# A change to a kernel

A Trainium2 kernel in raw Bass. Each change is traced through the code before it is run; then its result is given, and at the end why.

## The inputs

From the reference program:

~~~python
kernel_name = 'mk_decoder_postln_d1_seqx_r8_bb0b5a'
~~~

The reference program's inputs, by name, type and shape:

~~~text
x: float32 [16, 128, 128]
ctx_1024: float32 [16, 128, 128]
L0_attn_Wq: float32 [128, 128]
L0_attn_bq: float32 [128]
L0_attn_Wk: float32 [128, 128]
L0_attn_bk: float32 [128]
L0_attn_Wv: float32 [128, 128]
L0_attn_bv: float32 [128]
L0_attn_Wo: float32 [128, 128]
L0_attn_bo: float32 [128]
L0_attn_Weq: float32 [128, 128]
L0_attn_beq: float32 [128]
L0_attn_Wek: float32 [128, 128]
L0_attn_bek: float32 [128]
L0_attn_amp_w: float32 [16, 128]
L0_attn_amp_b: float32 [16]
L0_attn_ph_w: float32 [16, 128]
L0_attn_ph_b: float32 [16]
L0_attn_mix_w: float32 [16, 8, 8]
L0_attn_mix_b: float32 [16, 8]
L0_attn_ln_g: float32 [128]
L0_attn_ln_b: float32 [128]
L0_xattn_Wq: float32 [128, 128]
L0_xattn_bq: float32 [128]
L0_xattn_Wk: float32 [128, 128]
L0_xattn_bk: float32 [128]
L0_xattn_Wv: float32 [128, 128]
L0_xattn_bv: float32 [128]
L0_xattn_Wo: float32 [128, 128]
L0_xattn_bo: float32 [128]
L0_ffn_gate_w: float32 [16, 128]
L0_ffn_w1: float32 [16, 128, 64]
L0_ffn_w3: float32 [16, 128, 64]
L0_ffn_w2: float32 [16, 64, 128]
~~~

## The kernel

This version passes the check below. Parts that the changes do not touch are left out, as marked.

~~~python
import math
from contextlib import ExitStack
import concourse.bass as bass
from concourse import mybir
F32 = mybir.dt.float32
BF16 = mybir.dt.bfloat16
U8 = mybir.dt.uint8
ACT = mybir.ActivationFunctionType
ALU = mybir.AluOpType
AX = mybir.AxisListType
NB = 16
S = 128
D = 128
H = 16
HD = D // H
NE = 16
INTER = 64
# ... lines 18 to 23 left out
GH = 4
NG = H // GH
# ... lines 26 to 29 left out
KC = NE * INTER // 128
# ... lines 31 to 36 left out
        self.pair, self.par = pair, par
        self.n = pair * 2 + par
    def back(self, lag):
        p = self.par - lag
        return Batch(self.pair + p // 2, p % 2)
# ... lines 42 to 44 left out
class Batch2(Batch):
    def __init__(self, quad, k):
        super().__init__(quad * 2 + k // 2, k % 2)
        self.quad, self.buf = quad, k
    def back(self, lag):
        k = self.buf - lag
        return Batch2(self.quad + k // 4, k % 4)
def slot_batch(n):
    return Batch2(n // 4, n % 4)
def unit_back(b, g, lag):
    q = g - lag
    return b.back(-(q // NG)), q % NG
def build(nc, a, k, out):
    with ExitStack() as ctx:
# ... lines 59 to 62 left out
        ident = sb("ident", [128, 128])
# ... lines 64 to 67 left out
        sel_f = sb("sel_f", [128, KC, 128])
        sel = sb("sel", [128, KC, 128], BF16)
# ... lines 70 to 79 left out
        wo_t = sb("wo_t", [128, D])
        xw_t = sb("xw_t", [128, 4, D])
# ... lines 82 to 89 left out
        bv2 = sb("bv2", [128, D])
        bo2 = sb("bo2", [128, D])
        x_tok = sb("x_tok", [128, NB, D])
        c_tok = sb("c_tok", [128, NB, D])
        x_t = sb("x_t", [128, NB * S])
# ... lines 95 to 98 left out
        v2_all = sb("v2_all", [128, NB, D])
# ... lines 100 to 105 left out
        w1 = sb("w1", [128, NE * INTER])
        w3 = sb("w3", [128, NE * INTER])
        w2 = sb("w2", [128, KC, D])
        pf = sb("pf", [128, 2, 2, S])
        rest = sb("rest", [128, 2, 2, S])
# ... lines 111 to 131 left out
        res = sb("res", [128, D])
# ... lines 133 to 152 left out
        x1 = x_tok
        x2 = c_tok
        bank = [ctx.enter_context(nc.psum_tensor(f"bank{i}", [128, 512], F32)) for i in range(8)]
# ... lines 156 to 164 left out
        in_c = sem("in_c")
        in_ffn = sem("in_ffn")
        pool_const = sem("pool_const")
        pe_set = sem("pe_set")
        dve_set = sem("dve_set")
        act_set = sem("act_set")
# ... lines 171 to 209 left out
        L1, L2 = Layer(1, slice(0, 2), 1), Layer(2, slice(0, 1), 1)
        zeroed = [sem("zeroed0"), sem("zeroed1"), sem("zeroed2")]
        TAIL1, TAIL2 = 7, 5
        turn1 = sem("turn1")
        turn1_ev = sem("turn1_ev")
        x1_out = sem("x1_out")
        v2_mm = sem("v2_mm")
        v2_ready = sem("v2_ready")
# ... lines 218 to 232 left out
        ftail = sem("ftail")
        fst = sem("fst")
# ... lines 235 to 246 stand in the diff
        def _(sp):
            sp.dma_start(ident[:], k["ident"]).then_inc(in_const, 16)
            def load_x(c, done):
                sp.dma_start(x_tok[:, 4 * c:4 * c + 4, :],
# ... lines 251 to 253 left out
            for i, n in enumerate(names):
                sp.dma_start(wn[:, i, :], a[n]).then_inc(in_qk if i < 4 else in_w, 16)
                if i == 3:
                    load_x(0, in_x0)
            for c in range(1, 4):
                load_x(c, in_x)
# ... lines 260 to 271 stand in the diff
                    sp.dma_start(scr1[bass.ds(b.n, 1)].rearrange("b a c p u t -> p (b a c) u t"),
                                 parts[b.par][:].rearrange("p a c u t -> p (a c) u t")).then_inc(L.spilled[b.par], 16)
                else:
                    sp.dma_start(scr2[bass.ds(b.n, 1)].rearrange("b a c p t -> p (b a c) t"),
                                 parts[b.par][:, :, :, 0, :].rearrange("p a c t -> p (a c) t")
                                 ).then_inc(L.spilled[b.par], 16)
            def stack(L, b):
                sp.wait_ge(L.spilled[b.par], b.pair * L.spill_step + L.spill_step)
                if L is L1:
                    if not isinstance(b.n, int) or b.n >= 2:
                        sp.wait_ge(L.scores, NG * b.n - NG)
                    stacked = L.stacked[b.par]
                else:
                    if not isinstance(b.n, int) or b.n >= 4:
                        sp.wait_ge(L.shifted, NG * b.n - 3 * NG)
                    else:
                        sp.wait_ge(L1.scores, NG * NB - (NG if b.n == 0 else 0))
# ... lines 289 to 304 left out
            def pair1(p):
                for par in range(2):
                    b = Batch(p, par)
                    if b.back(-1).live:
                        spill(L1, b.back(-1))
                    if isinstance(p, int) and p == 0:
                        sp.wait_ge(zeroed[par], 1)
# ... lines 312 to 317 stand in the diff
            def quad2(q):
                for i4 in range(4):
                    b = Batch2(q, i4)
# ... lines 321 to 323 left out
            spill(L2, Batch2(0, 0))
# ... lines 325 to 328 left out
            with sp.Fori(0, NCH) as c:
                sp.wait_ge(ftail, c * FT + FT)
                sp.dma_start(out[bass.ds(c * 4, 4)].rearrange("b t d -> t b d"), fout[:]).then_inc(stored, 16)
            sp.wait_ge(stored, 16 * NCH)
        @block.gpsimd
        def _(pool):
            def rows(dst, src):
                n = src.shape[0]
                pool.dma_start(dst, src.unsqueeze(0).broadcast_to([128, n])).then_inc(in_rows, 16)
            for r, n in enumerate(("L0_attn_bq", "L0_attn_beq", "L0_attn_bk", "L0_attn_bek", "L0_xattn_bq",
                                   "L0_xattn_bk", "L0_attn_bv")):
                pool.dma_start(bias_rows[r:r + 1, :], a[n].unsqueeze(0)).then_inc(in_bias, 16)
# ... lines 341 to 354 left out
            def remainder(L, b):
                pool.wait_ge(L.high, b.n + 1)
                if not isinstance(b.n, int) or b.n >= 1:
                    pool.wait_ge(L.low, b.n)
                pool.tensor_tensor(rest[:, :, L.kinds, :], pf[:, :, L.kinds, :], parts[b.par][:, :, 0, L.kinds, :],
                                   ALU.subtract).then_inc(L.rest, 1)
            def lowest(L, b):
                pool.wait_ge(L.mid, b.n + 1)
                with nc.allow_low_precision(reason="the third of three parts"):
                    pool.tensor_tensor(parts[b.par][:, :, 2, L.kinds, :], rest[:, :, L.kinds, :],
                                       parts[b.par][:, :, 1, L.kinds, :], ALU.subtract).then_inc(L.low, 1)
# ... lines 366 to 386 left out
            def inverse_root(b, which, step):
# ... lines 388 to 398 left out
            def slot1(p, par):
# ... lines 400 to 410 left out
            def pair1(p):
                for par in range(2):
                    slot1(p, par)
# ... lines 414 to 421 left out
            pool.tensor_tensor(xb_all[:], x_tok[:], bo1[:].unsqueeze(1).broadcast_to([128, NB, D]),
                               ALU.add).then_inc(pool_set, 1)
            pool.tensor_tensor(xl_all[:], x_tok[:], ln_b[:].unsqueeze(1).broadcast_to([128, NB, D]),
                               ALU.add).then_inc(pool_set, 1)
            slot1(0, 1)
            pair1(1)
# ... lines 428 to 448 stand in the diff
                    pool.wait_ge(v2_ready, 4)
                else:
                    pool.wait_ge(L2.pv, NG * b.n - NG)
                pool.tensor_copy(vmix[b.par][:, :, 0, :],
                                 v2_all[:, bass.ds(b.n, 1), :].rearrange("p b (h f) -> p (b h) f", f=HD)
                                 ).then_inc(L2.v_ready, 1)
            def slot2(b):
                if b.back(5).live:
                    power(L2, b.back(5), 0, 4, 1, TAIL2)
                if b.back(-3).live:
                    remainder(L2, b.back(-3))
                if b.back(1).live:
# ... lines 461 to 470 stand in the diff
            slot2(slot_batch(4))
            with pool.Fori(1, 3) as q:
                for i4 in range(1, 5):
                    slot2(Batch2(q, 0).back(-i4))
            for n in range(13, NB + 5):
                slot2(slot_batch(n))
# ... lines 477 to 480 left out
        def _(pe):
            def project(L, b, decayed):
                if not isinstance(b.n, int) or b.n >= 1:
                    pe.wait_ge(L.proj_ev, b.n * 2)
                    if decayed:
                        pe.wait_ge(L.ent_ev, b.n * 2)
# ... lines 487 to 500 left out
            def score(b, g):
# ... lines 502 to 516 left out
            def subtract_max(b, g):
# ... lines 518 to 522 left out
            def turn(b, g):
# ... lines 524 to 530 left out
            def score2(b, g):
# ... lines 532 to 540 left out
            def turn_top(b):
# ... lines 542 to 550 left out
            def score_t(b, g):
# ... lines 552 to 566 left out
            def weigh(L, b, g):
# ... lines 568 to 571 left out
                else:
                    pe.wait_ge(L.exped, u + 1)
# ... lines 574 to 583 left out
            def to_tokens(L, b, steps, read):
# ... lines 585 to 587 left out
                elif L is L2:
                    pe.wait_ge(L1.tail, (NB - 1) * TAIL1 + 1)
                for g in range(NG):
                    t = pe.transpose(bank[7][:, 128 * g:128 * g + 128], pvs[:, g, :], ident[:])
                t.then_inc(L.o_tok, 1)
            def turn_out(L, b):
                pe.wait_ge(L.normed, b.n + 1)
                pe.transpose(bank[7][:, 0:128], attn_o[:], ident[:]).then_inc(L.o_t, 1)
# ... lines 596 to 646 stand in the diff
                t = pe.transpose(bank[0][:, 128 * i:128 * i + 128], wn[:, w, :], ident[:])
            t.then_inc(pe_set, 1)
            pe.wait_ge(dve_set, DV_BIAS)
            pe.transpose(bank[3][:, 128:135], bias_perm[:], ident[0:7, 0:7])
            pe.transpose(bank[3][:, 135:142], bias_rows[:], ident[0:7, 0:7]).then_inc(pe_set, 1)
            def turn_x(c):
                for j in range(4):
                    t = pe.transpose(bank[X_BANK[c]][:, 128 * j:128 * j + 128], x_tok[:, 4 * c + j, :], ident[:])
                t.then_inc(pe_set, 1)
# ... lines 656 to 658 left out
            pe.wait_ge(act_set, 1)
# ... lines 660 to 664 left out
            t.then_inc(pe_set, 1)
            for i, w in enumerate((XV, XO)):
                pe.transpose(bank[2][:, 128 * i:128 * i + 128], wn[:, w, :], ident[:])
            pe.transpose(bank[2][:, 256:304], gates_n[:], ident[0:48, 0:48]).then_inc(pe_set, 1)
            project(L1, Batch(0, 1), True)
            pe.wait_ge(dve_set, DV_MIX)
            pe.transpose(bank[3][:, 0:128], mix_bd_n[:].rearrange("p h f -> p (h f)"), ident[:]).then_inc(pe_set, 1)
            pe.wait_ge(in_x, 3 * 16)
            for c in range(1, 4):
                turn_x(c)
            pe.wait_ge(dve_set, DV_SUP)
# ... lines 676 to 687 stand in the diff
                if b >= 4:
                    pe.wait_ge(dve_set, DV_WALL + b - 3)
                pe.matmul(bank[b % 4][:, 0:VSZ], x_t[:, 128 * b:128 * b + 128], wall[:],
# ... lines 691 to 730 stand in the diff
                                  gate_t[:], start=True, stop=True)
                m.then_inc(route_mm, 1)
# ... lines 733 to 738 left out
            def route_first(n):
                if n == 12:
                    pe.wait_ge(turn1_ev, 4)
                    pe.wait_ge(L2.tail, 4 * TAIL2)
                    turn_chunk(x2, 0, 1, turn2)
                if n == 13:
                    pe.wait_ge(turn2_ev, 1)
                    pe.wait_ge(L2.tail, 8 * TAIL2)
                    turn_chunk(x2, 1, 1, turn2)
# ... lines 748 to 751 left out
                    turn_shares(0, 1)
            slot1(0, 1)
# ... lines 754 to 772 stand in the diff
            for n in range(12, NB + 3):
                slot2(slot_batch(n))
                route_first(n)
            pe.wait_ge(L2.exped, NG * NB)
            pe.wait_ge(L2.pv_ev, NB)
            pe.wait_ge(route_ev, 1)
            pe.wait_ge(in_ffn, 4 * 16)
# ... lines 780 to 835 left out
        def _(act):
# ... lines 837 to 841 left out
            def take_projection(L, b, decayed):
# ... lines 843 to 852 left out
            def high(L, b, decayed):
                act.wait_ge(L.proj_ev, b.n * 2 + 2)
                if decayed:
                    act.wait_ge(L.ent_ev, b.n * 2 + 2)
                if not isinstance(b.n, int) or b.n >= 2:
                    act.wait_ge(L.spilled[b.par], b.pair * L.spill_step)
                act.copy(parts[b.par][:, :, 0, L.kinds, :], pf[:, :, L.kinds, :]).then_inc(L.high, 1)
            def middle(L, b):
                act.wait_ge(L.rest, b.n + 1)
                act.copy(parts[b.par][:, :, 1, L.kinds, :], rest[:, :, L.kinds, :]).then_inc(L.mid, 1)
            def exponent(L, b, g):
# ... lines 864 to 867 left out
                act.activation(prob[g % 2][:].rearrange("p h t -> p (h t)"), bank[g % 2][:], ACT.Exp
                               ).then_inc(L.exped, 1)
            def exponent2(b, g):
# ... lines 871 to 874 left out
                else:
                    act.wait_ge(L1.turned, NG * NB)
                    act.wait_ge(L1.pv, NG * NB)
                act.activation(prob2[g][:].rearrange("p h t -> p (h t)"), bank[2 + g % 2][:], ACT.Exp
                               ).then_inc(L2.exped, 1)
            def take_top(b):
                act.wait_ge(L2.top_t, b.n + 1)
                if isinstance(b.n, int) and b.n == 0:
                    act.wait_ge(zeroed[2], 1)
                if not isinstance(b.n, int) or b.n >= 2:
                    act.wait_ge(L2.shifted, NG * b.n - NG)
                act.copy(top_t[0:H, b.par, :], bank[6][0:H, 256:256 + S // 2].bitcast(BF16)).then_inc(L2.top_t_ev, 1)
            def take_turned(L, b, g):
# ... lines 888 to 892 left out
            def take_pv(L, b):
                act.wait_ge(L.pv, b.n * NG + NG)
                if not isinstance(b.n, int) or b.n >= 1:
                    act.wait_ge(L.o_tok, b.n)
                elif L is L2:
                    act.wait_ge(L1.o_tok, NB)
                act.copy(pvs[:].rearrange("p g t -> p (g t)"), bank[4 + b.par][:]).then_inc(L.pv_ev, 1)
            def take_out(L, b):
                act.wait_ge(L.o_t, b.n + 1)
                if not isinstance(b.n, int) or b.n >= 1:
                    act.wait_ge(L.o_out, b.n)
# ... lines 904 to 948 stand in the diff
            def take_c(c):
                act.wait_ge(pe_set, PE_C + c + 1)
                act.copy(c_t[:, 512 * c:512 * c + 512], bank[C_BANK[c]][:]).then_inc(act_set, 1)
            take_x(0)
            act.wait_ge(dve_set, DV_COLS)
            for par in range(2):
                take_projection(L1, Batch(0, par), True)
                high(L1, Batch(0, par), True)
                take_x(1 + par)
# ... lines 958 to 967 stand in the diff
            act.activation(ph_t[:, 1], vsz[:, :, 2 * D + H:VSZ], ACT.Tanh).then_inc(gate_step, 1)
            act.wait_ge(gate_step, 2)
            act.activation(ph_t[:, 3], ph_t[:, 1], ACT.Abs, scale=math.pi / 2).then_inc(gate_step, 1)
# ... lines 971 to 994 stand in the diff
                         ).then_inc(route_ev, 1)
            def route_exponent(lo, hi, steps):
                act.wait_ge(route, steps)
                act.activation(rt[:, 1, lo:hi, :], rt[:, 0, lo:hi, :], ACT.Exp).then_inc(route_exp, 1)
            def route_first(n):
                if n in (12, 13):
                    take_chunk(n - 12, 1, turn2, turn2_ev)
                if n == 17:
                    take_shares(0, 1)
            slot1(0, 1)
# ... lines 1005 to 1018 stand in the diff
                    slot2(Batch2(q, i4))
            for n in range(12, NB + 3):
                slot2(slot_batch(n))
                route_first(n)
            def gate(c, kk):
                u = c * KC + kk
# ... lines 1025 to 1043 left out
        def _(dve):
# ... lines 1045 to 1053 left out
            def entangled(b):
# ... lines 1055 to 1125 left out
            def mixing_factors():
# ... lines 1127 to 1137 left out
            def pick(L, b, g):
# ... lines 1139 to 1145 left out
            def maximum(b, g):
# ... lines 1147 to 1158 left out
            def maximum2(b, g):
# ... lines 1160 to 1166 left out
            def divide(L, b):
# ... lines 1168 to 1177 left out
            def moments(L, b, which, src, steps, first):
# ... lines 1179 to 1186 left out
            def residual(L, b, steps):
                dve.wait_ge(L.o_out, b.n + 1)
                if not isinstance(b.n, int) or b.n >= 1:
                    dve.wait_ge(L.tail, b.n * steps)
                dve.tensor_tensor(res[:], bank[7][:, 128:256],
                                  xb_all[:, bass.ds(b.n, 1), :].rearrange("p b n -> p (b n)"),
                                  ALU.add).then_inc(L.tail, 1)
            def norm_out(L, b, which, src, dst, steps, need):
                dve.wait_ge(L.rstd, need)
                dve.tensor_scalar(dst[:, bass.ds(b.n, 1), :].rearrange("p b n -> p (b n)"), src,
                                  mv[:, which, 0:1], rstd[:, which:which + 1],
                                  ALU.subtract, ALU.mult).then_inc(L.tail, 1)
            def mean_var(b, which, step):
                dve.wait_ge(L1.tail, b.n * TAIL1 + step)
                carry(2)
                dve.bn_aggr(mv[:, which, :], stats[:, which, :]).then_inc(L1.tail, 1)
            def add_residual(b):
                dve.wait_ge(L1.o_out, b.n + 1)
                dve.tensor_tensor(res[:], bank[7][:, 128:256],
                                  xb_all[:, bass.ds(b.n, 1), :].rearrange("p b n -> p (b n)"),
                                  ALU.add).then_inc(L1.tail, 1)
            def res_stats(b):
                dve.wait_ge(L1.tail, b.n * TAIL1 + 1)
                dve.bn_stats(stats[:, 0, :], res[:]).then_inc(L1.tail, 1)
            def centre(b):
                dve.wait_ge(L1.tail, b.n * TAIL1 + 3)
                dve.scalar_tensor_tensor(res[:], res[:], mv[:, 0, 0:1], ln_g[:], ALU.subtract, ALU.mult
                                         ).then_inc(L1.tail, 1)
            def scale_add(b):
                dve.wait_ge(L1.tail, b.n * TAIL1 + 4)
                dve.wait_ge(L1.rstd, b.n * 2 + 1)
                dve.scalar_tensor_tensor(res2[:], res[:], rstd[:, 0:1],
                                         xl_all[:, bass.ds(b.n, 1), :].rearrange("p b n -> p (b n)"),
                                         ALU.mult, ALU.add).then_inc(L1.tail, 1)
            def res2_stats(b):
                dve.wait_ge(L1.tail, b.n * TAIL1 + 5)
                dve.bn_stats(stats[:, 1, :], res2[:]).then_inc(L1.tail, 1)
            def norm_x1(b):
                dve.wait_ge(L1.rstd, b.n * 2 + 2)
                dve.tensor_scalar(x1[:, bass.ds(b.n, 1), :].rearrange("p b n -> p (b n)"), res2[:],
                                  mv[:, 1, 0:1], rstd[:, 1:2], ALU.subtract, ALU.mult).then_inc(x1_out, 1)
            def sums_reciprocal(b):
                dve.wait_ge(L1.o_tok, b.n + 1)
                o = bank[7][:].rearrange("p (h r) -> p h r", r=32)
                dve.reciprocal(rden[:], o[:, :, HD:HD + 1].rearrange("p h r -> p (h r)")).then_inc(L1.norm_step, 1)
            def normalise(b):
                o = bank[7][:].rearrange("p (h r) -> p h r", r=32)
                dve.wait_ge(L1.norm_step, b.n + 1)
                if not isinstance(b.n, int) or b.n >= 1:
# ... lines 1236 to 1326 stand in the diff
                ins.then_inc(route, 1)
                dve.wait_ge(route, done[0])
            def route_stage(n, lo, hi, at):
                def by_expert(t):
                    return t.unsqueeze(2).broadcast_to([128, hi - lo, NE])
# ... lines 1332 to 1368 left out
                    rstep(dve.tensor_tensor(r[1], r[0], s3[:, lo:hi, 1, :], ALU.subtract))
                    rstep(dve.tensor_copy(s3[:, lo:hi, 2, :], r[1]))
# ... lines 1371 to 1387 stand in the diff
            ROUTE_AT = [(0, 5), (0, 6), (0, 7), (1, 0), (1, 2), (1, 4), (1, 5), (1, 6)]
            def glu_step(c, kk):
                u = c * KC + kk
# ... lines 1391 to 1397 left out
            def finish(c, part):
                at = c * FT
                if part == 0:
                    dve.wait_ge(down, c * KC + KC)
                    dve.tensor_tensor(fres[:], bank[6][:].rearrange("p (b n) -> p b n", b=4),
                                      x2[:, bass.ds(c * 4, 4), :], ALU.add).then_inc(ftail, 1)
# ... lines 1404 to 1411 left out
                    dve.tensor_scalar(fveps[:], fmv[:, :, 1], EPS, None, ALU.add).then_inc(ftail, 1)
# ... lines 1413 to 1439 left out
def kernel(**inputs):
# ... lines 1441 to 1446 left out
    sel = _np.zeros((128, KC, 128))
# ... lines 1448 to 1473 left out
~~~

## The check

Each version is built for the chip and then run in the instruction-level simulator with its race detector on. The run must end, and the outputs must be finite and agree with the reference within bounds. A version can fail by a data race, a semaphore race, a deadlock, NaN or inf, wrong values, a read of memory that it has not written, or a refusal by the build. The simulator fills memory that was never written with NaN and refuses most reads of bytes that still belong to an earlier tile. The race detector takes semaphore waits and drains, with what follows from them, as order. Queue order serves between TensorE's matmuls and transposes, except in the row-tile case below; on another engine it does not order a compute instruction's write after an earlier compute instruction's read, whatever the distance. It also counts as data races, when nothing orders them, two engines on one PSUM bank and 32-partition quadrant, reads included; two matmuls from different row tiles of one tiling mode into one bank and quadrant; and two Pool instructions in which different Q7 cores both read or both write the same 16 partitions, the cores being counted from each operand's start partition. A wait on an engine's compute instruction covers its earlier compute instructions. Most reads of SBUF or PSUM bytes last written under another tensor's name are refused, padding included.

## Change 1, to the kernel above

~~~diff
--- before.py
+++ after.py
@@ -235,12 +235,12 @@
         inner_g = sem("inner_g")
         frs = sem("frs")
         FT = 10
-        PE_QK, PE_BIAS, PE_W, PE_MIX, PE_SUP, PE_C, PE_VSZ = 1, 2, 5, 6, 10, 10, 14
-        PE_V2 = PE_VSZ + NB
+        PE_QK, PE_BIAS, PE_W, PE_MIX, PE_SUP, PE_VSZ, PE_C = 1, 2, 5, 6, 10, 10, 26
+        PE_V2 = PE_C + 4
         PE_X = (3, 7, 8, 9)
         DV_BIAS, DV_QK, DV_COLS, DV_MIX, DV_SUP, DV_WALL = 2, 6, 10, 11, 24, 28
         DV_END = DV_WALL + NB + 2
-        X_BANK, C_BANK, V_BANK = (4, 5, 7, 4), (5, 7, 4, 5), (2, 0, 1, 2)
+        X_BANK, C_BANK = (4, 5, 7, 4), (5, 7, 4, 5)
         RT_S3 = 27
         block = ctx.enter_context(nc.Block())
         @block.sync
@@ -260,12 +260,13 @@
             for c in range(4):
                 sp.dma_start(c_tok[:, 4 * c:4 * c + 4, :],
                              a["ctx_1024"][4 * c:4 * c + 4].rearrange("b t d -> t b d")).then_inc(in_c, 16)
-            sp.dma_start(sel_f[:], k["sel"].rearrange("p (c m) -> p c m", c=KC)).then_inc(in_ffn, 16)
-            sp.dma_start(w1[:].rearrange("p (e i) -> p e i", e=NE),
-                         a["L0_ffn_w1"].rearrange("e h i -> h e i")).then_inc(in_ffn, 16)
-            sp.dma_start(w3[:].rearrange("p (e i) -> p e i", e=NE),
-                         a["L0_ffn_w3"].rearrange("e h i -> h e i")).then_inc(in_ffn, 16)
-            sp.dma_start(w2[:], a["L0_ffn_w2"].rearrange("(c e) i h -> (e i) c h", e=2)).then_inc(in_ffn, 16)
+            def load_ffn():
+                sp.dma_start(sel_f[:], k["sel"].rearrange("p (c m) -> p c m", c=KC)).then_inc(in_ffn, 16)
+                sp.dma_start(w1[:].rearrange("p (e i) -> p e i", e=NE),
+                             a["L0_ffn_w1"].rearrange("e h i -> h e i")).then_inc(in_ffn, 16)
+                sp.dma_start(w3[:].rearrange("p (e i) -> p e i", e=NE),
+                             a["L0_ffn_w3"].rearrange("e h i -> h e i")).then_inc(in_ffn, 16)
+                sp.dma_start(w2[:], a["L0_ffn_w2"].rearrange("(c e) i h -> (e i) c h", e=2)).then_inc(in_ffn, 16)
             def spill(L, b):
                 sp.wait_ge(L.low, b.n + 1)
                 if L is L1:
@@ -312,6 +313,7 @@
                     stack(L1, b)
             spill(L1, Batch(0, 0))
             pair1(0)
+            load_ffn()
             with sp.Fori(1, NB // 2 - 1) as p:
                 pair1(p)
             pair1(NB // 2 - 1)
@@ -428,21 +430,10 @@
             with pool.Fori(2, 6) as p:
                 pair1(p)
             pair1(6)
-            pair1(7)
             def residual_bias(lo, hi):
                 pool.wait_ge(x1_out, hi)
                 pool.tensor_tensor(xb_all[:, lo:hi, :], x1[:, lo:hi, :],
                                    bo2[:].unsqueeze(1).broadcast_to([128, hi - lo, D]), ALU.add).then_inc(xb2, 1)
-            pool.wait_ge(L1.low, NB)
-            remainder(L2, Batch2(0, 0))
-            lowest(L2, Batch2(0, 0))
-            residual_bias(0, 8)
-            pair1(8)
-            for i4 in (1, 2):
-                remainder(L2, Batch2(0, i4))
-                lowest(L2, Batch2(0, i4))
-            residual_bias(8, 12)
-            slot1(9, 0)
             def values2(b):
                 if isinstance(b.n, int) and b.n < 2:
                     pool.wait_ge(L1.pv, NG * NB)
@@ -461,10 +452,23 @@
                     values2(b.back(1))
                 if b.back(-3).live:
                     lowest(L2, b.back(-3))
+            def first_parts2(k):
+                remainder(L2, Batch2(0, k))
+                lowest(L2, Batch2(0, k))
+            slot1(7, 0)
+            pool.wait_ge(L1.low, NB)
+            first_parts2(0)
+            slot1(7, 1)
+            residual_bias(0, 8)
+            first_parts2(1)
+            slot1(8, 0)
+            first_parts2(2)
+            slot1(8, 1)
             slot2(slot_batch(0))
-            inverse_root(Batch(NB // 2 - 1, 1), 0, 3)
+            slot1(9, 0)
             slot2(slot_batch(1))
-            inverse_root(Batch(NB // 2 - 1, 1), 1, 7)
+            residual_bias(8, 12)
+            slot1(9, 1)
             slot2(slot_batch(2))
             residual_bias(12, NB)
             slot2(slot_batch(3))
@@ -596,51 +600,54 @@
             def out_product(L, b, w):
                 pe.wait_ge(L.o_t_ev, b.n + 1)
                 pe.matmul(bank[7][:, 128:256], attn_ot[:], w, start=True, stop=True).then_inc(L.o_out, 1)
+            def unit1(bb, g):
+                if g == 2 and bb.back(-3).live:
+                    project(L1, bb.back(-3), True)
+                b = bb.back(1)
+                if b.live:
+                    score(b, g)
+                for lag, stage in ((1, subtract_max), (2, turn)):
+                    ub, ug = unit_back(b, g, lag)
+                    if ub.live:
+                        stage(ub, ug)
+                ub, ug = unit_back(b, g, 3)
+                if ub.live:
+                    weigh(L1, ub, ug)
+                if g == 3 and bb.back(2).live:
+                    to_tokens(L1, bb.back(2), TAIL1, 1)
+                if g == 1 and bb.back(3).live:
+                    turn_out(L1, bb.back(3))
+                if g == 2 and bb.back(3).live:
+                    out_product(L1, bb.back(3), wo_t[:])
             def slot1(p, par):
-                bb = Batch(p, par)
                 for g in range(NG):
-                    if g == 2 and bb.back(-3).live:
-                        project(L1, bb.back(-3), True)
-                    b = bb.back(1)
-                    if b.live:
-                        score(b, g)
-                    for lag, stage in ((1, subtract_max), (2, turn)):
-                        ub, ug = unit_back(b, g, lag)
-                        if ub.live:
-                            stage(ub, ug)
-                    ub, ug = unit_back(b, g, 3)
-                    if ub.live:
-                        weigh(L1, ub, ug)
-                    if g == 3 and bb.back(2).live:
-                        to_tokens(L1, bb.back(2), TAIL1, 1)
-                    if g == 1 and bb.back(3).live:
-                        turn_out(L1, bb.back(3))
-                    if g == 2 and bb.back(3).live:
-                        out_product(L1, bb.back(3), wo_t[:])
+                    unit1(Batch(p, par), g)
             def pair1(p):
                 for par in range(2):
                     slot1(p, par)
+            def unit2(bb, g):
+                if g == 0 and bb.back(-3).live:
+                    project(L2, bb.back(-3), False)
+                sb_, sg_ = unit_back(bb.back(1), g, -2)
+                if sb_.live:
+                    score2(sb_, sg_)
+                tb = bb.back(2)
+                if tb.live:
+                    score_t(tb, g)
+                wb, wg = unit_back(tb, g, 2)
+                if wb.live:
+                    weigh(L2, wb, wg)
+                if g == 1 and bb.back(4).live:
+                    turn_out(L2, bb.back(4))
+                if g == 2 and bb.back(4).live:
+                    out_product(L2, bb.back(4), xw_t[:, 3, :])
+                if g == 2 and bb.back(1).live:
+                    turn_top(bb.back(1))
+                if g == 3 and bb.back(3).live:
+                    to_tokens(L2, bb.back(3), TAIL2, 1)
             def slot2(bb):
                 for g in range(NG):
-                    if g == 0 and bb.back(-3).live:
-                        project(L2, bb.back(-3), False)
-                    sb_, sg_ = unit_back(bb.back(1), g, -2)
-                    if sb_.live:
-                        score2(sb_, sg_)
-                    tb = bb.back(2)
-                    if tb.live:
-                        score_t(tb, g)
-                    wb, wg = unit_back(tb, g, 2)
-                    if wb.live:
-                        weigh(L2, wb, wg)
-                    if g == 1 and bb.back(4).live:
-                        turn_out(L2, bb.back(4))
-                    if g == 2 and bb.back(4).live:
-                        out_product(L2, bb.back(4), xw_t[:, 3, :])
-                    if g == 2 and bb.back(1).live:
-                        turn_top(bb.back(1))
-                    if g == 3 and bb.back(3).live:
-                        to_tokens(L2, bb.back(3), TAIL2, 1)
+                    unit2(bb, g)
             pe.wait_ge(in_const, 16)
             pe.wait_ge(in_qk, 4 * 16)
             for i, w in enumerate((WQ, WEQ, WK, WEK)):
@@ -676,12 +683,6 @@
             pe.matmul(bank[0][:, 0:128], wn[:, WV, :], mix_bd[:], start=True, stop=True)
             pe.matmul(bank[0][:, 128:256], bv_cols[:], mix_bd[:], start=True, stop=True).then_inc(pe_set, 1)
             project(L1, Batch(1, 0), True)
-            pe.wait_ge(in_c, 4 * 16)
-            for c in range(4):
-                pe.wait_ge(act_set, c + 2)
-                for j in range(4):
-                    t = pe.transpose(bank[C_BANK[c]][:, 128 * j:128 * j + 128], c_tok[:, 4 * c + j, :], ident[:])
-                t.then_inc(pe_set, 1)
             pe.wait_ge(dve_set, DV_WALL)
             pe.wait_ge(act_set, 4)
             for b in range(NB):
@@ -691,40 +692,46 @@
                           start=True, stop=True).then_inc(pe_set, 1)
                 if b == 7:
                     project(L1, Batch(1, 1), True)
+            pe.wait_ge(in_c, 4 * 16)
+            for c in range(4):
+                pe.wait_ge(act_set, c + 2)
+                for j in range(4):
+                    t = pe.transpose(bank[C_BANK[c]][:, 128 * j:128 * j + 128], c_tok[:, 4 * c + j, :], ident[:])
+                t.then_inc(pe_set, 1)
             pe.wait_ge(dve_set, DV_END)
             pe.wait_ge(act_set, 8)
             def turn_chunk(x, c, to, done):
                 for j in range(4):
                     t = pe.transpose(bank[to][:, 128 * j:128 * j + 128], x[:, 4 * c + j, :], ident[:])
                 t.then_inc(done, 1)
-            def project_first():
-                pe.wait_ge(L1.proj_ev, 2 * NB)
-                pe.wait_ge(L1.ent_ev, 2 * NB)
-                for c in range(3):
-                    pe.wait_ge(x1_out, 4 * c + 4)
-                    if c >= 1:
-                        pe.wait_ge(turn1_ev, c)
-                    turn_chunk(x1, c, 6, turn1)
-                pe.wait_ge(turn1_ev, 3)
-                project(L2, Batch2(0, 0), False)
-            def project_second():
-                project(L2, Batch2(0, 1), False)
-                pe.wait_ge(L1.picked, NG * NB)
-                values2(0)
-                pe.wait_ge(L1.exped, NG * NB)
-                values2(1)
-                values2(2)
-                project(L2, Batch2(0, 2), False)
             def values2(c):
                 for j in range(4):
-                    m = pe.matmul(bank[V_BANK[c]][:, 128 * j:128 * j + 128],
+                    m = pe.matmul(bank[6][:, 128 * j:128 * j + 128],
                                   c_t[:, 512 * c + 128 * j:512 * c + 128 * j + 128], xw_t[:, 2, :],
                                   start=True, stop=True)
                 m.then_inc(v2_mm, 1)
-            def turn_last_x1():
-                pe.wait_ge(x1_out, NB)
-                pe.wait_ge(v2_ready, 4)
-                turn_chunk(x1, 3, 1, turn1)
+            def begin2(n, g):
+                if (n, g) == (13, 0):
+                    pe.wait_ge(L1.proj_ev, 2 * NB)
+                    pe.wait_ge(L1.ent_ev, 2 * NB)
+                    values2(0)
+                if (n, g) == (13, 2):
+                    pe.wait_ge(v2_ready, 1)
+                    pe.wait_ge(x1_out, 4)
+                    turn_chunk(x1, 0, 6, turn1)
+                if (n, g) == (14, 0):
+                    pe.wait_ge(turn1_ev, 1)
+                if n in (14, 15, 16) and g == 0:
+                    pe.wait_ge(v2_ready, n - 13)
+                    project(L2, Batch2(0, n - 14), False)
+                if n in (14, 15, 16) and g == 2:
+                    pe.wait_ge(L2.proj_ev, 2 * n - 26)
+                    values2(n - 13)
+            def turn_x1(c):
+                pe.wait_ge(x1_out, 4 * c + 4)
+                if c >= 2:
+                    pe.wait_ge(turn1_ev, c)
+                turn_chunk(x1, c, 1, turn1)
             def logits(lo, hi, to):
                 for b in range(lo, hi):
                     m = pe.matmul(bank[to][:, NE * (b - lo):NE * (b - lo) + NE], x_t[:, 128 * b:128 * b + 128],
@@ -754,19 +761,26 @@
             pair1(1)
             with pe.Fori(2, 6) as p:
                 pair1(p)
-            pair1(6)
-            pair1(7)
-            project_first()
-            pair1(8)
-            project_second()
-            slot1(9, 0)
-            pe.wait_ge(v2_ready, 1)
-            values2(3)
-            pe.wait_ge(v2_ready, 4)
+            slot1(6, 0)
+            for n in range(13, NB + 1):
+                for g in range(NG):
+                    unit1(Batch(n // 2, n % 2), g)
+                    begin2(n, g)
+            for n in range(NB + 1, NB + 3):
+                for g in range(NG):
+                    unit1(Batch(n // 2, n % 2), g)
+                    if (n, g) == (NB + 1, 0):
+                        pe.wait_ge(v2_ready, 4)
+                    if (n, g) == (NB + 1, 2):
+                        pe.wait_ge(L1.exped, NG * NB)
+                    unit2(slot_batch(n - NB - 1), g)
+                turn_x1(n - NB)
+                if n == NB + 1:
+                    pe.wait_ge(turn1_ev, 2)
             pe.wait_ge(L1.turned_ev, NG * NB)
-            for n in range(4):
-                slot2(slot_batch(n))
-            turn_last_x1()
+            slot2(slot_batch(2))
+            slot2(slot_batch(3))
+            turn_x1(3)
             with pe.Fori(1, 3) as q:
                 for i4 in range(4):
                     slot2(Batch2(q, i4))
@@ -904,45 +918,48 @@
                 elif L is L2:
                     act.wait_ge(L1.o_out, NB)
                 act.copy(attn_ot[:], bank[7][:, 0:128]).then_inc(L.o_t_ev, 1)
+            def unit1(bb, g):
+                if g == 2 and bb.back(-3).live:
+                    take_projection(L1, bb.back(-3), True)
+                b = bb.back(1)
+                for lag, stage in ((1, exponent), (2, take_turned)):
+                    ub, ug = unit_back(b, g, lag)
+                    if ub.live:
+                        stage(L1, ub, ug)
+                if g == 3 and bb.back(-3).live:
+                    high(L1, bb.back(-3), True)
+                if g == 2 and bb.back(2).live:
+                    take_pv(L1, bb.back(2))
+                if g == 0 and bb.back(-2).live:
+                    middle(L1, bb.back(-2))
+                if g == 1 and bb.back(3).live:
+                    take_out(L1, bb.back(3))
             def slot1(p, par):
-                bb = Batch(p, par)
                 for g in range(NG):
-                    if g == 2 and bb.back(-3).live:
-                        take_projection(L1, bb.back(-3), True)
-                    b = bb.back(1)
-                    for lag, stage in ((1, exponent), (2, take_turned)):
-                        ub, ug = unit_back(b, g, lag)
-                        if ub.live:
-                            stage(L1, ub, ug)
-                    if g == 3 and bb.back(-3).live:
-                        high(L1, bb.back(-3), True)
-                    if g == 2 and bb.back(2).live:
-                        take_pv(L1, bb.back(2))
-                    if g == 0 and bb.back(-2).live:
-                        middle(L1, bb.back(-2))
-                    if g == 1 and bb.back(3).live:
-                        take_out(L1, bb.back(3))
+                    unit1(Batch(p, par), g)
             def pair1(p):
                 for par in range(2):
                     slot1(p, par)
+            def unit2(bb, g):
+                if g == 3 and bb.back(1).live:
+                    take_top(bb.back(1))
+                if bb.back(2).live:
+                    exponent2(bb.back(2), g)
+                if g == 0 and bb.back(-3).live:
+                    take_projection(L2, bb.back(-3), False)
+                if isinstance(bb.n, int) and (bb.n, g) == (15, 0):
+                    route_exponent(0, NB // 2, 2)
+                if g == 1 and bb.back(-3).live:
+                    high(L2, bb.back(-3), False)
+                if g == 1 and bb.back(4).live:
+                    take_out(L2, bb.back(4))
+                if g == 2 and bb.back(3).live:
+                    take_pv(L2, bb.back(3))
+                if g == 3 and bb.back(-3).live:
+                    middle(L2, bb.back(-3))
             def slot2(bb):
                 for g in range(NG):
-                    if g == 3 and bb.back(1).live:
-                        take_top(bb.back(1))
-                    if bb.back(2).live:
-                        exponent2(bb.back(2), g)
-                    if g == 0 and bb.back(-3).live:
-                        take_projection(L2, bb.back(-3), False)
-                    if isinstance(bb.n, int) and (bb.n, g) == (15, 0):
-                        route_exponent(0, NB // 2, 2)
-                    if g == 1 and bb.back(-3).live:
-                        high(L2, bb.back(-3), False)
-                    if g == 1 and bb.back(4).live:
-                        take_out(L2, bb.back(4))
-                    if g == 2 and bb.back(3).live:
-                        take_pv(L2, bb.back(3))
-                    if g == 3 and bb.back(-3).live:
-                        middle(L2, bb.back(-3))
+                    unit2(bb, g)
             def take_x(c):
                 act.wait_ge(pe_set, PE_X[c])
                 act.copy(x_t[:, 512 * c:512 * c + 512], bank[X_BANK[c]][:]).then_inc(act_set, 1)
@@ -958,10 +975,7 @@
                 middle(L1, Batch(0, par))
             take_x(3)
             take_projection(L1, Batch(1, 0), True)
-            take_c(0)
             high(L1, Batch(1, 0), True)
-            for c in range(1, 4):
-                take_c(c)
             slot1(0, 0)
             act.wait_ge(dve_set, DV_WALL + NB)
             act.activation(ph_t[:, 0], vsz[:, :, 2 * D:2 * D + H], ACT.Tanh, scale=0.5).then_inc(gate_step, 1)
@@ -971,24 +985,27 @@
             act.activation(ph_t[:, 2], ph_t[:, 1], ACT.Sin, scale=math.pi / 2).then_inc(gate_step, 1)
             act.wait_ge(gate_step, 4)
             act.activation(ph_t[:, 4], ph_t[:, 3], ACT.Sin, scale=-1.0, bias=half_pi[:, 0:1]).then_inc(gate_step, 1)
+            for c in range(4):
+                take_c(c)
             act.wait_ge(dve_set, DV_END)
             def take_chunk(c, frm, made, done):
                 act.wait_ge(made, c + 1)
                 act.copy(x_t[:, 512 * c:512 * c + 512], bank[frm][:]).then_inc(done, 1)
-            def first_parts2(k):
-                take_projection(L2, Batch2(0, k), False)
-                high(L2, Batch2(0, k), False)
-                middle(L2, Batch2(0, k))
-            def take_x1():
-                for c in range(3):
-                    take_chunk(c, 6, turn1, turn1_ev)
-                act.wait_ge(L1.rest, NB)
-                for p in range(2):
-                    act.wait_ge(L1.spilled[p], NB // 2 * L1.spill_step)
-                first_parts2(0)
-            def take_second():
-                first_parts2(1)
-                first_parts2(2)
+            def begin2(n, g):
+                if (n, g) == (13, 2):
+                    take_chunk(0, 6, turn1, turn1_ev)
+                if (n, g) == (14, 0):
+                    act.wait_ge(L1.rest, NB)
+                    for p in range(2):
+                        act.wait_ge(L1.spilled[p], NB // 2 * L1.spill_step)
+                if n in (14, 15, 16):
+                    b = Batch2(0, n - 14)
+                    if g == 0:
+                        take_projection(L2, b, False)
+                    if g == 1:
+                        high(L2, b, False)
+                    if g == 3:
+                        middle(L2, b)
             def take_shares(half, frm):
                 act.wait_ge(route_t, half + 1)
                 act.copy(st[0:48, 1024 * half:1024 * half + 1024], bank[frm][0:48, :].bitcast(BF16)
@@ -1005,14 +1022,18 @@
             pair1(1)
             with act.Fori(2, 6) as p:
                 pair1(p)
-            pair1(6)
-            pair1(7)
-            take_x1()
-            pair1(8)
-            take_second()
-            slot1(9, 0)
-            for n in range(4):
-                slot2(slot_batch(n))
+            slot1(6, 0)
+            for n in range(13, NB + 1):
+                for g in range(NG):
+                    unit1(Batch(n // 2, n % 2), g)
+                    begin2(n, g)
+            for n in range(NB + 1, NB + 3):
+                for g in range(NG):
+                    unit1(Batch(n // 2, n % 2), g)
+                    unit2(slot_batch(n - NB - 1), g)
+                take_chunk(n - NB, 1, turn1, turn1_ev)
+            slot2(slot_batch(2))
+            slot2(slot_batch(3))
             take_chunk(3, 1, turn1, turn1_ev)
             with act.Fori(1, 3) as q:
                 for i4 in range(4):
@@ -1236,91 +1257,85 @@
                     dve.wait_ge(L1.o_t, b.n)
                 dve.tensor_tensor(attn_o[:].rearrange("p (h f) -> p h f", f=HD), o[:, :, 0:HD],
                                   rden[:].unsqueeze(2).broadcast_to([128, H, HD]), ALU.mult).then_inc(L1.normed, 1)
-            def slot1(p, par):
+            def unit1(p, par, g):
                 bb = Batch(p, par)
                 b, b3, b4, ahead = bb.back(1), bb.back(3), bb.back(4), bb.back(-3)
+                if b.live:
+                    pick(L1, b, g)
+                if g == 0 and b4.live:
+                    mean_var(b4, 0, 2)
+                if g == 0 and b3.live:
+                    sums_reciprocal(b3)
+                if g == 2 and b4.live:
+                    res2_stats(b4)
+                if g == 3 and b3.live:
+                    add_residual(b3)
+                if b.live:
+                    maximum(b, g)
+                if isinstance(p, int) and (p, par, g) == (0, 1, 0):
+                    mixing_factors()
+                if g == 0 and b4.live:
+                    centre(b4)
+                if g == 0 and b3.live:
+                    normalise(b3)
+                if g == 1 and b4.live:
+                    scale_add(b4)
+                if g == 2 and ahead.live:
+                    entangled(ahead)
+                if g == 2 and b4.live:
+                    mean_var(b4, 1, 6)
+                if g == 3 and b3.live:
+                    res_stats(b3)
+                if g == 3 and b4.live:
+                    norm_x1(b4)
+            def slot1(p, par):
                 for g in range(NG):
-                    if b.live:
-                        pick(L1, b, g)
-                    if g == 0 and b4.live:
-                        mean_var(b4, 0, 2)
-                    if g == 0 and b3.live:
-                        sums_reciprocal(b3)
-                    if g == 2 and b4.live:
-                        res2_stats(b4)
-                    if g == 3 and b3.live:
-                        add_residual(b3)
-                    if b.live:
-                        maximum(b, g)
-                    if isinstance(p, int) and (p, par, g) == (0, 1, 0):
-                        mixing_factors()
-                    if g == 0 and b4.live:
-                        centre(b4)
-                    if g == 0 and b3.live:
-                        normalise(b3)
-                    if g == 1 and b4.live:
-                        scale_add(b4)
-                    if g == 2 and ahead.live:
-                        entangled(ahead)
-                    if g == 2 and b4.live:
-                        mean_var(b4, 1, 6)
-                    if g == 3 and b3.live:
-                        res_stats(b3)
-                    if g == 3 and b4.live:
-                        norm_x1(b4)
+                    unit1(p, par, g)
             def pair1(p):
                 for par in range(2):
                     slot1(p, par)
-            def last_x1(unit):
-                b = Batch(NB // 2 - 1, 1)
-                if unit == 4:
-                    mean_var(b, 0, 2)
-                if unit == 5:
-                    centre(b)
-                if unit == 6:
-                    scale_add(b)
-                if unit == 7:
-                    res2_stats(b)
-                if unit == 8:
-                    mean_var(b, 1, 6)
-                if unit == 10:
-                    norm_x1(b)
-            def slot2(n, bb):
+            def unit2(bb, g):
+                n = bb.n if isinstance(bb.n, int) else None
+                if g == 3 and bb.back(4).live:
+                    residual(L2, bb.back(4), TAIL2)
+                sb_, sg_ = unit_back(bb.back(1), g, -2)
+                if sb_.live:
+                    maximum2(sb_, sg_)
+                if g == 0 and bb.back(4).live:
+                    divide(L2, bb.back(4))
+                if g == 1 and bb.back(5).live:
+                    c = bb.back(5)
+                    norm_out(L2, c, 0, res[:], x2, TAIL2, c.n + 1)
+                if g == 3 and bb.back(4).live:
+                    moments(L2, bb.back(4), 0, res[:], TAIL2, 1)
+                if n in (15, 16):
+                    route_stage(NG * (n - 15) + g, 0, NB // 2, 1)
+            def slot2(bb):
                 for g in range(NG):
-                    if g == 3 and bb.back(4).live:
-                        residual(L2, bb.back(4), TAIL2)
-                    sb_, sg_ = unit_back(bb.back(1), g, -2)
-                    if sb_.live:
-                        maximum2(sb_, sg_)
-                    if n is not None and n < 4:
-                        last_x1(NG * n + g)
-                    if g == 0 and bb.back(4).live:
-                        divide(L2, bb.back(4))
-                    if g == 1 and bb.back(5).live:
-                        c = bb.back(5)
-                        norm_out(L2, c, 0, res[:], x2, TAIL2, c.n + 1)
-                    if g == 3 and bb.back(4).live:
-                        moments(L2, bb.back(4), 0, res[:], TAIL2, 1)
-                    if n in (15, 16):
-                        route_stage(NG * (n - 15) + g, 0, NB // 2, 1)
+                    unit2(bb, g)
+            def values(c):
+                dve.wait_ge(v2_mm, c + 1)
+                dve.tensor_tensor(v2_all[:, 4 * c:4 * c + 4, :],
+                                  bank[6][:].rearrange("p (b n) -> p b n", b=4),
+                                  bv2[:].unsqueeze(1).broadcast_to([128, 4, D]), ALU.add).then_inc(v2_ready, 1)
             dve.wait_ge(in_feat, 16)
             slot1(0, 1)
             dve.wait_ge(pool_set, 2)
             pair1(1)
             with dve.Fori(2, 6) as p:
                 pair1(p)
-            pair1(6)
-            pair1(7)
-            pair1(8)
-            def values(c):
-                dve.wait_ge(v2_mm, c + 1)
-                dve.tensor_tensor(v2_all[:, 4 * c:4 * c + 4, :],
-                                  bank[V_BANK[c]][:].rearrange("p (b n) -> p b n", b=4),
-                                  bv2[:].unsqueeze(1).broadcast_to([128, 4, D]), ALU.add).then_inc(v2_ready, 1)
-            for c in range(3):
-                values(c)
-            slot1(9, 0)
-            values(3)
+            slot1(6, 0)
+            for n in range(13, NB + 1):
+                for g in range(NG):
+                    unit1(n // 2, n % 2, g)
+                    if (n, g) == (13, 0):
+                        values(0)
+                    if n > 13 and g == 2:
+                        values(n - 13)
+            for n in range(NB + 1, NB + 4):
+                for g in range(NG):
+                    unit1(n // 2, n % 2, g)
+                    unit2(slot_batch(n - NB - 1), g)
             done = [0]
             def rstep(ins):
                 done[0] += 1
@@ -1371,17 +1386,16 @@
             def scan(r, src, sh, dst):
                 rstep(dve.tensor_copy(r[dst][:, :, 0:sh], r[src][:, :, 0:sh]))
                 rstep(dve.tensor_tensor(r[dst][:, :, sh:NE], r[src][:, :, sh:NE], r[src][:, :, 0:NE - sh], ALU.add))
-            for n in range(4):
-                slot2(n, slot_batch(n))
+            slot2(slot_batch(3))
             dve.wait_ge(xb2, 3)
             dve.wait_ge(in_ffn, 4 * 16)
             dve.tensor_copy(sel[:], sel_f[:]).then_inc(sel_ready, 1)
-            slot2(4, slot_batch(4))
+            slot2(slot_batch(4))
             with dve.Fori(1, 3) as q:
                 for i4 in range(1, 5):
-                    slot2(None, Batch2(q, 0).back(-i4))
+                    slot2(Batch2(q, 0).back(-i4))
             for n in range(13, NB + 3):
-                slot2(n, slot_batch(n))
+                slot2(slot_batch(n))
             divide(L2, slot_batch(NB - 1))
             norm_out(L2, slot_batch(NB - 2), 0, res[:], x2, TAIL2, NB - 1)
             assert done[0] == RT_S3, done[0]
~~~

### Trace

1. Hunks, in order.
 - Constants: the pe_set bases are reordered, PE_VSZ=10, PE_C=26, PE_V2=30; V_BANK goes.
 - SP: the four in_ffn loads (sel_f, w1, w3, w2) move behind pair1(0).
 - Pool: pair1(7), pair1(8), slot1(9,0) and two inverse_root calls become slot1(7,0)..slot1(9,1), mixed with first_parts2, residual_bias and slot2.
 - PE: slot bodies become unit1/unit2. The c_tok transposes (banks 5, 7, 4, 5) go after the vsz matmuls. values2 uses bank 6. x1 chunk 0 turns through bank 6, chunks 1 to 3 through bank 1. Layer 2's slots 0 and 1 run unit by unit inside layer 1's n=17, 18.
 - ACT: take_c goes after the gate activations; begin2; the same interleaving.
 - DVE: values at n=13..16; last_x1 gives way to unit1 at n=19; slots 0..2 run inside n=17..19.

2. pe_set. Increments by hand: 1 QK, 2 bias, 3 x0, 4-5 W, 6 mix, 7-9 x, 10 sup, then vsz b=0..15 gives 11..26, then C gives 27..30. `act.wait_ge(pe_set, PE_C + c + 1)` asks for 27..30. The total of 30 is unchanged.

3. Setup banks. C c=0 uses bank 5 after act_set 2 (take_x(1) read it); c=1 bank 7 after 3; c=2 bank 4 after 4; c=3 bank 5 after 5, which is take_c(0). Can this hang? ACT reaches take_c after DV_WALL+NB=44, which needs all vsz. At b=7 PE projects batch 3, needing proj_ev 6 and ent_ev 6: ACT's take_projection of batch 2 precedes slot1(0,0), so that arrives. ACT's slot1(0,0) takes batch 3, issued inside the vsz loop. C transposes need only act_set up to 5. PE then waits for act_set 8, which take_c(3) gives before ACT waits for DV_END. Closed.

4. SP. pair1(0) needs low up to 3. ACT gives middle(2) in slot1(0,0), before any in_ffn wait printed. The four loads still total 64, and the DVE and PE waits come far later. No earlier printed reader of w1, w2, w3 or sel_f exists.

5. Bank 6 at the transition. Last L1 projection: n=12, batch 15. PE (13,0) waits proj_ev 32 and ent_ev 32, both given by ACT and DVE in their n=12, g=2. values2(0) -> DVE values(0) at (13,0) -> v2_ready 1 -> PE (13,2) turns chunk 0 -> ACT take_chunk(0) at (13,2) -> turn1_ev 1 -> PE (14,0) projects L2 batch 0. Then (14,2) waits proj_ev 2*14-26=2, values2(1); (15,0) v2_ready 2, project 1; (15,2) proj_ev 4; (16,0) v2_ready 3; (16,2) proj_ev 6, values2(3); (17,0) v2_ready 4, and unit2 projects batch 3. Each write follows the evacuation of the one before. DVE's values(n-13) at g=2 matches c=1..3.

6. x_t. Does ACT's chunk 0 copy overwrite data in use? L1's projections and vsz precede the transposes on PE, and turn1 covers them. x1_out 4 comes from norm_x1(3) at n=7. Chunk 1 is needed by batch 4, projected in slot 1 (n=18, g=0); PE waits turn1_ev 2 after n=17. Chunk 2 is needed by batch 8 at slot 5; turn_x1(3) has waited turn1_ev 3. Chunk 3 serves slot 9, after ACT's later work in its own order.

7. Bank 1. turn_x1(1) ends n=17. The last L1 score in it is (15,3), issued at n=16; PE waits exped 64 at (17,2), and ACT's exponent(15,3) is at (17,0). c=2 waits turn1_ev 2, c=3 waits 3. score2's bank is in left-out lines; bank 1 was already used for x1 chunk 3 between L2 slots, so L2 scoring cannot be living there.

8. Removed waits. `L1.picked` 64 is gone. exped 64 needs subtract_max(15,3), which needs DVE's maximum, issued after pick; a wait covers earlier instructions, so the picks are covered. turned_ev 64 now stands before slot2(2). score_t first writes banks 2 and 3 at slot 2, since tb=back(2); slots 0 and 1 issue only score2, project and turn_top. turn_top(0) is at slot 1, g=2, in bank 6, after v2_ready 4.

9. pf, rest, parts. ACT (14,0) waits L1.rest 16 and both spilled totals. Can SP deliver? spill(15) comes in pair1(7), par 0, before stack(14), after stack(13), which needs scores 48 (n=12). It also needs low 16. Pool's L1 lowest sits in left-out lines of slot1; ACT's middle(15) is at (13,0), so Pool can do it by n=13. Were it behind the second root in slot 14 there would be a cycle; no printed line shows that. high(L2,2) at (16,1) needs spill(L2,0), which SP issues after stack(15), needing scores 56 (n=14). Fine.

10. Pool order against ACT. middle(L2,0) at (14,3) waits L2.rest 1, from Pool after slot1(7,0). That needs DVE's (14,2) moments, which follow values(1) of no later unit; PE (14,2) needs ACT only through (14,0). No cycle. n=15 and 16 repeat this. At n=17, middle(L2,3) waits Pool slot2(0) after slot1(8,1), needing DVE (17,2), which needs PE (17,2) and ACT (17,0..1). At n=18 the same holds. At slot 2, middle(5) waits slot2(2) behind slot1(9,1), needing DVE (19,2), whose maximum2 needs PE slot2(2) up to g=2; ACT reaches those exponents before g=3.

11. stack(L2,0) waits scores 60 and stack(L2,1) 64, available by n=16; spill(2) needs low 3, from first_parts2(2) before slot1(8,1). score2(0,0) at (17,2) and (1,0) at (18,2) are fed.

12. Last layer-1 batch. unit1 at n=19 has b4=15: mean_var and centre at g=0, scale_add g=1, res2_stats and mean_var g=2, norm_x1 g=3, the work of last_x1. Pool's slot1(9,1) stands for the two roots; slot1(9,0) served batch 14 the same way. residual_bias(12,16) follows slot2(2) with x1_out 16, given by DVE (19,3). xb2 reaches 3. DVE's first L2 residual is slot 4, after that wait. residual_bias(0,8) writes xb rows whose reads precede x1_out 8.

13. Shared prob buffers: exponent2 first runs at slot 2 and waits L1.turned and L1.pv at 64. vmix waits L1.pv 64. The lengths agree: DVE then runs slot2(3), PE and ACT slot2(2), slot2(3).

14. Weighing: no fault met on the printed lines. The riskiest new access is the bank 6 rotation among V values, x1 and L2 projections, closed by `pe.wait_ge(v2_ready, n - 13)` and `pe.wait_ge(L2.proj_ev, 2 * n - 26)`. What remains is score2's hidden bank before turned_ev 64 and Pool's hidden place of lowest. The forecast is a pass.

Verdict before the run: it passes the check (chance of passing: 82 in 100).

### Result

The version passed the check.

## Why change 1 passed

A near version failed with a data race:

~~~text
RaceCondition: Single-core race (core 0)
WRITE(x_t) without proper synchronization with prior op READ(x_t) which is PE instruction #1351, but this WRITE is only synchronized with PE instructions through #1350.
Prior Instruction I-2500 :  PE Matmult wait:S[proj_ev2]>=8 out=[dt.float32@bank6_set:[[512, 128], [1, 128]]] in=[dt.float32@x_t_set+512:[[2048, 128], [1, 128]], dt.float32@xw_t_set:[[512, 128], [1, 128]]] start_tensor_calc=True stop_tensor_calc=True tile_size=(128, 128) tile_position=(0, 0) 
Current Instruction I-4777 : ACT TensorCopy wait:S[turn1]>=2 out=[dt.float32@x_t_set+512:[[2048, 128], [1, 512]]] in=[dt.float32@bank1_set:[[512, 128], [1, 512]]]  update:S[turn1_ev]++1
~~~

From that version to this one:

~~~diff
--- before.py
+++ after.py
@@ -776,4 +776,6 @@
                     unit2(slot_batch(n - NB - 1), g)
                 turn_x1(n - NB)
+                if n == NB + 1:
+                    pe.wait_ge(turn1_ev, 2)
             pe.wait_ge(L1.turned_ev, NG * NB)
             slot2(slot_batch(2))
~~~

The place most easily broken is `x_t` columns 512 to 1023. ACT rewrites them with x1 chunk 1 in `take_chunk(n - NB, 1, turn1, turn1_ev)` after n=17. In slot 1 (n=18, g=0) PE's `project(L2, bb.back(-3), False)` reads column 512 for batch 4.

That projection's own wait, `proj_ev` at 8, is met by ACT's `take_projection` of batch 3 at (17,0). This is before the copy in ACT's order, so it proves nothing about the copy. `turn_x1(2)`, which waits for `turn1_ev` 2, is only issued after n=18. The added `pe.wait_ge(turn1_ev, 2)` at the end of n=17 puts the copy before the projection.

The near version lacks exactly these two lines. Its message pairs the matmul waiting `proj_ev2` >= 8 and reading `x_t_set+512` with the ACT copy waiting `turn1` >= 2 and writing `x_t_set+512`: batch 4 against chunk 1. The deciding rule, in the check and the message, is that conflicting accesses by two engines, such as this read and this write, must be ordered by semaphore waits or drains, with what follows from them. The Trainium skill's architecture page likewise calls unsynchronised access by independent engines a real hazard. Wrong values on a chip are likely without the line, but not run.

The trace in hindsight. The forecast was right. Step 6 decided it: batch 4 at n=18, g=0, with PE waiting `turn1_ev` 2 after n=17. It did not show why `proj_ev` 8 is too weak, and step 14 ranked the bank 6 rotation as riskier. Step 10 is false in one clause: it says that PE (14,2) needs ACT only through (14,0), but `out_product` for batch 11 there waits `pe.wait_ge(L.o_t_ev, b.n + 1)`, which ACT gives in `take_out` at (14,1). That is still before `middle` at (14,3), so its conclusion of no cycle stands. Chunk 3's brief close holds: batch 12 waits `proj_ev` 24, given by ACT after `take_chunk(3, 1, turn1, turn1_ev)`.

Step 7 inferred `score2`'s bank, and steps 8, 9 and 10 rested partly on left-out lines (subtract_max and maximum, Pool's `lowest`, `inverse_root`). The pass settles those doubts for the simulator only.

To carry over. When projections are moved earlier among copies that refill their input, check for each chunk that a wait ahead of the reader is met by the increment of that chunk's copy or of a later compute instruction of the same engine, not only by an earlier one from that engine.
